# A change to a kernel

A Trainium2 kernel in Tile. Each change is traced through the code before it is run; then its result is given, and at the end why.

## The inputs

From the reference program:

~~~python
kernel_name = 'mk_gnn_resnorm_d4_gnn_r16_4814f0'
~~~

The reference program's inputs, by name, type and shape:

~~~text
x: float32 [3125, 256]
src: int32 [100000]
dst: int32 [100000]
L0_gnn_Wq: float32 [4, 256, 64]
L0_gnn_bq: float32 [4, 64]
L0_gnn_Wk: float32 [4, 256, 64]
L0_gnn_bk: float32 [4, 64]
L0_gnn_Wv: float32 [4, 256, 64]
L0_gnn_bv: float32 [4, 64]
L0_gnn_Wskip: float32 [4, 256, 64]
L0_gnn_bskip: float32 [4, 64]
L0_gnn_Wout: float32 [256, 256]
L0_gnn_bout: float32 [256]
L0_gnn_ln_g: float32 [256]
L0_gnn_ln_b: float32 [256]
L1_gnn_W: float32 [256, 256]
L1_gnn_a_src: float32 [4, 64]
L1_gnn_a_dst: float32 [4, 64]
L1_gnn_gat_b: float32 [256]
L1_gnn_ln1_g: float32 [256]
L1_gnn_ln1_b: float32 [256]
L1_gnn_W1: float32 [256, 512]
L1_gnn_b1: float32 [512]
L1_gnn_W2: float32 [512, 256]
L1_gnn_b2: float32 [256]
L1_gnn_ln2_g: float32 [256]
L1_gnn_ln2_b: float32 [256]
L2_gnn_w11: float32 [256, 256]
L2_gnn_b11: float32 [256]
L2_gnn_w12: float32 [256, 256]
L2_gnn_b12: float32 [256]
L2_gnn_w21: float32 [256, 256]
L2_gnn_b21: float32 [256]
L2_gnn_w22: float32 [256, 256]
L2_gnn_b22: float32 [256]
L3_gnn_W1: float32 [256, 256]
L3_gnn_b1: float32 [256]
L3_gnn_W2: float32 [256, 256]
L3_gnn_att_src: float32 [256]
L3_gnn_att_dst: float32 [256]
L3_gnn_b2: float32 [256]
~~~

## The kernel

This version passes the check below. Parts that the changes do not touch are left out, as marked.

~~~python
import heapq
from contextlib import ExitStack
import concourse.bass as bass
import concourse.tile as tile
from concourse import mybir
from concourse.bass import IndirectOffsetOnAxis
from concourse.act_sets import SETS
from concourse.masks import make_identity
F32 = mybir.dt.float32
F32R = mybir.dt.float32r
BF = mybir.dt.bfloat16
I32 = mybir.dt.int32
# ... lines 13 to 15 left out
PSUM = bass.MemoryType.PSUM
DRAM = bass.MemoryType.DRAM
N, D, E, H, HD = 3125, 256, 100000, 4, 64
P = 125
NT = 25
NP = 3126
CW = [500] * 6 + [126]
RW = [500] * 6 + [125]
NCH = 7
GR = 5
EPAD = 512
LEAD = 0.12
# ... lines 28 to 30 left out
BIG = 1e30
LOW, HIGH = -60.0, 20.0
SHARE = 3
def bcast_row(ap, n, parts=P):
    return bass.AP(tensor=ap.tensor, offset=ap.offset, ap=[[0, parts], [1, n]])
class Gnn:
    def __init__(self, tc, ctx, ins, out):
        self.tc, self.nc, self.ctx, self.out = tc, tc.nc, ctx, out
# ... lines 39 to 42 left out
        self.const = c = ctx.enter_context(tc.tile_pool(name="const", bufs=1))
        self.dram = d = ctx.enter_context(tc.tile_pool(name="dram", bufs=1, space=DRAM))
# ... lines 45 to 53 left out
        self.onef = c.tile([128, 128], F32, name="onef")
        nc.vector.memset(self.onef, 1.0)
        nc.vector.tensor_copy(self.ids[:, P:], self.onef[:P, :1])
# ... lines 57 to 59 left out
        nc.vector.memset(self.bigb, BIG)
        self.lnb = c.tile([128, 1], F32, name="lnb")
        nc.vector.memset(self.lnb, 2.0 ** -63)
        self.Ad = [d.tile([P, NT, CW[i]], F32, name=f"Ad{i}") for i in range(NCH)]
        self.k2d = d.tile([HD + 1, H, NP], F32, name="k2d")
# ... lines 65 to 67 left out
        self.bad = c.tile([128, 8], F32, name="bad")
        nc.vector.memset(self.bad, 0.0)
    def act_set(self, name):
        i = [s.name for s in SETS].index(name)
        nc = self.nc
        nc.scalar.add_instruction(mybir.InstLoadActFuncSet(
            name=nc.get_next_instruction_name(), engine=nc.scalar.engine, ins=[], outs=[], act_func_set_id=i))
    def pool(self, ctx, name, bufs, space=None, **kw):
# ... lines 76 to 86 stand in the diff
        smp = wk.tile([1, 782], I32, name="smp")
        nc.sync.dma_start(smp, bass.AP(tensor=dst.tensor, offset=dst.offset, ap=[[0, 1], [128, 782], [1, 1]]))
        srt = wk.tile([P, 801], I32, name="srt")
        nc.sync.dma_start(srt, bass.AP(tensor=dst.tensor, offset=dst.offset, ap=[[800, P], [1, 801]]))
        nc.gpsimd.iota(self.iota, pattern=[[1, P], [0, OH]], base=0, channel_multiplier=0,
                       allow_small_or_imprecise_dtypes=True)
        gv = wk.tile([P, 5], F32, name="gv")
        nc.gpsimd.iota(gv, pattern=[[GR * P, 5]], base=0, channel_multiplier=GR,
                       allow_small_or_imprecise_dtypes=True)
        nc.vector.memset(self.loT, 200.0)
        nc.vector.memset(self.coT, 200.0)
# ... lines 98 to 104 stand in the diff
        junk = wk.tile([P, 800], F32, name="junk")
        cc = wk.tile([P, 5], F32, name="cc")
        for q in range(5):
            nc.vector.tensor_scalar(junk[:, :782].rearrange("p (a b)->p a b", a=2), sb[:, :, :391],
                                    gv[:, q:q + 1], 0.0, op0=ALU.is_lt, op1=ALU.add, accum_out=cc[:, q:q + 1])
        base = wk.tile([P, 5], F32, name="base")
        nc.vector.tensor_scalar(base, cc, -1.0, 0.0, op0=ALU.add, op1=ALU.max)
        nc.vector.tensor_scalar(base, base, 128.0, None, op0=ALU.mult)
        bi = wk.tile([P, 5], I32, name="bi")
        nc.vector.tensor_copy(bi, base)
        ch = wk.tile([P, 5, 128], I32, name="ch")
# ... lines 116 to 118 left out
        yield 0.4
        cnt = wk.tile([P, 5], F32, name="cnt")
# ... lines 121 to 123 left out
        ri = wk.tile([P, 5], I32, name="ri")
        nc.vector.tensor_tensor(out=ri, in0=base, in1=cnt, op=ALU.add)
        de = wk.tile([P, 5, 257], I32, name="de")
        se = wk.tile([P, 5, 256], I32, name="se")
# ... lines 128 to 133 left out
        yield 0.7
        dl = wk.tile([P, 5, 257], F32, name="dl")
        for q in range(5):
            nc.vector.tensor_scalar(dl[:, q], de[:, q], gv[:, q:q + 1], None, op0=ALU.subtract)
        ov = wk.tile([P, 5], F32, name="ov")
        nc.vector.tensor_scalar(ov, dl[:, :, 256], float(GR), 0.0, op0=ALU.is_lt, op1=ALU.add,
                                accum_out=self.bad[:P, 0:1])
        sf = wk.tile([P, 5, 256], F32, name="sf")
        nc.vector.tensor_copy(sf, se)
        hi = wk.tile([P, 5, 256], F32, name="hi")
        nc.vector.tensor_scalar(hi, sf, 1.0 / P, 0.5 / P - 0.5, op0=ALU.mult, op1=ALU.add)
        nc.vector.tensor_copy(se, hi)
        nc.vector.tensor_copy(hi, se)
        lo, col = sf, wk.tile([P, 5, 256], F32, name="col")
        nc.vector.scalar_tensor_tensor(lo, hi, -float(P), sf, op0=ALU.mult, op1=ALU.add)
        nc.vector.scalar_tensor_tensor(col, dl[:, :, :256], float(NT), hi, op0=ALU.mult, op1=ALU.add)
# ... lines 150 to 156 stand in the diff
        yield 0.98
        dg = self.edge_pool.tile([P, 5, GR], F32, name="dg")
        for q in range(5):
            for d in range(GR):
                nc.vector.tensor_scalar(junk[:, :256], dl[:, q, :256], float(d), 0.0, op0=ALU.is_equal, op1=ALU.add,
                                        accum_out=dg[:, q, d:d + 1])
        degd = self.dram.tile([N], F32, name="degd")
        nc.sync.dma_start(degd.rearrange("(q p d) -> p q d", q=5, d=GR), dg)
        nc.sync.dma_start(self.deg, degd.rearrange("(t p) -> p t", p=P))
    def counts(self, dt, A):
        nc, L = self.nc, self.L
        q, r = divmod(dt, 5)
        def onehots(j, n):
            oh = []
            C = n + n % 2
            for T, nm in ((self.loT, "ol"), (self.coT, "oc")):
                o = L["ab"].tile([128, 2, P, OH], BF, name=nm)
                nc.vector.tensor_tensor(
                    out=o[:, :, :, :C], in0=self.iota[:, :, :C].unsqueeze(1).to_broadcast([128, 2, P, C]),
                    in1=T[:, q, :, r, j:j + C].unsqueeze(2).to_broadcast([128, 2, P, C]), op=ALU.is_equal)
# ... lines 177 to 180 left out
        yield
        for i, (j, n) in enumerate(parts):
# ... lines 183 to 185 left out
            pa = L["pb"].tile([128, 2, 512], F32, name="b")
# ... lines 187 to 190 left out
            for k in range((n + 3) // 4):
                m = min(4, n - 4 * k)
                o = GR * (j + 4 * k)
                nc.scalar.copy(A[:, :, o:o + GR * m], pa[:P, k, :m * P].rearrange("p (d h)->p h d", h=NT))
            yield
        c, o = divmod(dt, 4)
        nc.sync.dma_start(self.Ad[c][:, :, o * P:(o + 1) * P], A.bitcast(F32))
    def mask(self, A, h, B, ps, dg=None):
# ... lines 199 to 201 left out
        pt = ps.tile([128, 2, 4, 128], F32, name="pa")
        for u in range(n):
            nc.tensor.matmul(pt[:P, u // 4, u % 4, :P + 1], A[:, h + u], ids, start=True, stop=True)
        for k in range((n + 3) // 4):
            m = min(4, n - 4 * k)
            nc.scalar.activation(B[:, 4 * k * P:(4 * k + m) * P].rearrange("p (a b)->p a b", a=m), pt[:P, k, :m, :P], AF.Relu,
                                 bias=self.bigb[:P], scale=-BIG)
            if dg is not None:
# ... lines 210 to 233 stand in the diff
                nc.sync.dma_start(wk[:, b, :, t, :], self.Wk[b * 128:(b + 1) * 128].rearrange("p (h k) -> p h k", h=H))
# ... lines 235 to 325 stand in the diff
        n = RW[c] // P
        steps = n * (16 + 11)
        done = 0
        def masks(u):
            dt = 4 * c + u
            A = L["a1"].tile([P, NT, P], F32R if fast else F32, name="At")
            if fast:
                yield from self.counts(dt, A)
            else:
                nc.sync.dma_start(A, self.Ad[c][:, :, u * P:(u + 1) * P])
            yield
            B = L["bt"].tile([P, N], BF, name="Bt")
            dg = None if fast else L["sm"].tile([P, NT], F32, name="dg")
            for j in range(0, NT, 8):
                self.mask(A, j, B[:, j * P:min(j + 8, NT) * P], psm_view(L["pb"], "b"), dg)
                yield
            if not fast:
                nc.vector.tensor_reduce(self.deg[:, dt:dt + 1], dg, axis=AX.X, op=ALU.add)
            Bs[u] = B
        def queries():
            q1 = L["q"].tile([128, H, 500], F32R, name="q1")
            q2 = L["q"].tile([HD + 1, H, 500], F32R, name="q2")
# ... lines 348 to 354 stand in the diff
                    h = 2 * pr + j
                    for b in range(2):
                        for t in range(2):
                            nc.tensor.matmul(pq[t * HD:(t + 1) * HD, j, :w], L["wq"][:, b, h * HD:(h + 1) * HD], xt[:, b, :w],
                                             start=b == 0, stop=b == 1)
                    nc.scalar.activation(q1[:, h, :w], pq[:, j, :w], AF.Identity, bias=bq[:, h:h + 1])
                    nc.vector.scalar_tensor_tensor(q1[HD:, h, :w], pq[HD:, j, :w], bq[HD:, h:h + 1], q1[HD:, h, :w].bitcast(F32),
                                                   op0=ALU.add, op1=ALU.subtract)
                nc.scalar.copy(q2[:HD, 2 * pr:2 * pr + 2, :w], q1[:HD, 2 * pr:2 * pr + 2, :w])
                yield LEAD + 0.02
        Bs = {}
        xt = L["x"].tile([128, 2, 500], F32, name="xt")
        nc.sync.dma_start(xt[:, :, :w], self.xT.rearrange("(b p) n -> p b n", p=128)[:, :, o:o + w])
        if c == 0:
            for _ in queries():
                yield 0.0
        for _ in masks(0):
            done += 1
            yield LEAD * done / 11
        yield LEAD + 0.01
        if c:
            yield from queries()
        done = 11
        q1, q2 = q[c]
        for u in range(n):
            nxt = masks(u + 1) if u + 1 < n else iter(())
            mx = L["sm"].tile([P, H, 4], F32, name="mx")
            B = Bs.pop(u)
            for jp in range(4):
                for h in range(H):
                    ss = L["pb"].tile([128, 2, 512], F32, name="b")
                    k = 1 if jp == 3 else 2
                    for j in range(k):
                        cw = CW[2 * jp + j]
                        k0 = (2 * jp + j) * 500
                        self.mm(ss[:P, j, :cw], q1[:, h, u * P:(u + 1) * P], self.k1[:, h, k0:k0 + cw], start=True, stop=not (c == 0 and k == 2 and h % 2))
                    rw = RW[2 * jp]
                    s_, b_ = ss[:P, :k, :rw], B[:, jp * 1000:jp * 1000 + k * rw].rearrange("p (a b)->p a b", a=k)
                    if c == 0 and k == 2 and h % 2:
                        for j in range(k):
                            nc.tensor.matmul(ss[:P, j, :rw], self.idn, b_[:, j], start=False, stop=True)
                        sb = L["e"].tile([P, H, 500], F32, name="e").bitcast(BF)[:, 0, :].rearrange("p (a b)->p a b", a=k)
                        nc.scalar.copy(sb, s_)
                        nc.vector.tensor_scalar(sb, sb, 0.0, None, op0=ALU.add, op1=ALU.max, accum_out=mx[:, h, jp:jp + 1])
                    else:
                        nc.vector.tensor_tensor_reduce(out=s_, in0=s_, in1=b_, scale=1.0, scalar=-3e38,
                                                       op0=ALU.subtract, op1=ALU.max, accum_out=mx[:, h, jp:jp + 1])
                    done += 1
                    yield max(done / steps, LEAD + 0.02)
                    if h != 1:
                        for _ in nxt:
                            done += 1
                            yield max(done / steps, LEAD + 0.02)
                            break
            for _ in nxt:
                done += 1
                yield max(done / steps, LEAD + 0.02)
            m = L["sm"].tile([P, H], F32, name="m")
            nc.vector.tensor_reduce(m, mx, axis=AX.X, op=ALU.max)
# ... lines 414 to 420 stand in the diff
        self.nc.tensor.matmul(*args, **kw)
        if self.small:
            self.nc.tensor.matmul(*self.small.pop(0), start=True, stop=True)
    def flush(self):
        while self.small:
            self.nc.tensor.matmul(*self.small.pop(0), start=True, stop=True)
    def l0_attend(self, q, mT):
        nc, L = self.nc, self.L
        steps = [(c, s) for c in range(NCH) for s in range(NT)]
        ats, es, nums, accs = {}, {}, {}, {}
        def load(c, s):
# ... lines 432 to 438 stand in the diff
            at = ats.pop((c, s))
            k2 = L["ld"].tile([HD + 1, H, P], F32R, name="k2")
            nc.sync.dma_start(k2.bitcast(F32), self.k2d[:, :, s * P:(s + 1) * P])
            v = L["ld"].tile([P, D], F32, name="v", bufs=LAG + 2)
            nc.sync.dma_start(v, self.v0d[:, s])
            e = L["e"].tile([P, H, 500], F32, name="e")
            es[c, s] = e, v
            for pr in range(2):
                ss = L["pb"].tile([128, 2, 512], F32, name="b")
                for j in range(2):
                    h = 2 * pr + j
# ... lines 450 to 457 stand in the diff
                accs[c] = L["acc"].tile([P, H, 500], F32, name="acc")
            if s:
                acc, e = accs[c][:, :, :CW[c]], lambda s: es[c, s][0][:, :, :CW[c]]
                a, b, o = acc if s > 1 else e(0), e(s), acc
                for eng, x in ((nc.gpsimd, slice(0, 4)),) if c < NCH - 2 else ((nc.gpsimd, slice(0, 2)), (nc.vector, slice(2, 4))):
                    eng.tensor_tensor(out=o[:, x], in0=a[:, x], in1=b[:, x], op=ALU.add)
        def values(c, s, pr):
            w = CW[c]
            if (c, pr) not in nums:
                nums[c, pr] = L["pnum"].tile([128, 512], F32, name=f"num{pr}")
            e, v = es[c, s]
            for j in range(2):
                h = 2 * pr + j
                nc.tensor.matmul(nums[c, pr][j * HD:(j + 1) * HD, :w], v[:, h * HD:(h + 1) * HD], e[:, h, :w],
                                 start=s == 0, stop=s == NT - 1)
        def finish(c):
            w, n = CW[c], RW[c] // P
            m = L["m"].tile([128, 2, 500], F32, name="mT")
            for pr in range(2):
                nc.scalar.copy(m[:, pr, :w], nums[c, pr][:, :w])
            yield
            acc = accs.pop(c)
            dp = L["pb"].tile([128, 2, 512], F32, name="b")
            for u in range(n):
                for h in range(H):
                    self.small.append((dp[:P, 0, H * u + h:H * u + h + 1], acc[:, h, u * P:(u + 1) * P], self.onef[:P, :1]))
            yield
            self.flush()
            rec = L["sm"].tile([P, 4, H], F32, name="rec")
            nc.vector.tensor_scalar(rec[:, :n], dp[:P, 0, :n * H].rearrange("p (u h)->p u h", h=H), 1e-16, None, op0=ALU.add)
            nc.vector.reciprocal(rec[:, :n], rec[:, :n])
            yield
            rp = L["pb"].tile([128, 2, 512], F32, name="b")
            for u in range(n):
                for h in range(H):
                    self.small.append((rp[(h % 2) * HD:(h % 2 + 1) * HD, h // 2, u * P:(u + 1) * P],
                                       rec[:, u, h:h + 1].to_broadcast([P, HD]), self.idf[:P, :P]))
            yield
            self.flush()
            nc.vector.tensor_tensor(out=m[:, :, :n * P], in0=m[:, :, :n * P], in1=rp[:, :, :n * P], op=ALU.mult)
            mT[c] = m
        fin = None
        at = 1 + LEAD
        yield at
        for i in range(len(steps) + LAG):
            now = steps[i] if i < len(steps) else None
            if now:
                for x in steps[i:i + AHEAD + 1] if i == 0 else steps[i + AHEAD:i + AHEAD + 1]:
                    load(*x)
            ws = weights(*now) if now else iter(())
            for pr in range(2):
# ... lines 509 to 513 left out
                at += (0.5 if not now or now[0] < NCH - 1 else 0.13) / NT
                yield at
# ... lines 516 to 523 left out
        for _ in fin:
            pass
        yield at
    def l0_rest(self, c, mTs):
        nc, L = self.nc, self.L
        w = RW[c]
        mT = mTs[c]
        n = w // P
        xt = L["x"].tile([128, 2, 500], F32, name="xt")
        nc.sync.dma_start(xt[:, :, :w], self.xT.rearrange("(b p) n -> p b n", p=128)[:, :, c * 500:c * 500 + w])
        sk = L["pb"].tile([128, 2, 512], F32, name="b")
        for pr in range(2):
            for b in range(2):
                nc.tensor.matmul(sk[:, pr, :w], L["wsk"][:, b, pr * 128:(pr + 1) * 128], xt[:, b, :w], start=b == 0, stop=b == 1)
            nc.vector.scalar_tensor_tensor(mT[:, pr, :w], sk[:, pr, :w], L["bsk"][:, pr:pr + 1], mT[:, pr, :w], op0=ALU.add, op1=ALU.add)
        yield 0.05
        hs, xs, ms = {}, {}, {}
        def load(u):
            dt = c * 4 + u
            xs[u] = xn = L["n"].tile([P, D], F32, name="xn", bufs=3)
            nc.sync.dma_start(xn, self.x[dt * P:(dt + 1) * P])
            hs[u] = hh = L["n"].tile([P, D], F32, name="hh", bufs=5)
            nc.gpsimd.tensor_tensor(out=hh, in0=xn, in1=L["bo"], op=ALU.add)
            nc.gpsimd.tensor_tensor(out=xn, in0=xn, in1=L["lb"], op=ALU.add)
        def residual(u):
            hh = hs[u]
            po = L["pb"].tile([128, 2, 512], F32, name="b")
            for b in range(2):
                nc.tensor.matmul(po[:P, 0, :D], mT[:, b, u * P:(u + 1) * P], L["wo"][:, b], start=b == 0, stop=b == 1)
            nc.vector.tensor_tensor(out=hh, in0=po[:P, 0, :D], in1=hh, op=ALU.add)
            ms[u] = self.stats(L["n"], hh)
        def norm1(u):
            mv, hh = ms[u], hs[u]
            nc.vector.scalar_tensor_tensor(hh, hh, mv[:, 0:1], L["lg"], op0=ALU.subtract, op1=ALU.mult)
# ... lines 558 to 566 left out
        def turn(u):
            tr = L["pb"].tile([128, 2, 512], F32, name="b")
            for b in range(2):
                nc.tensor.transpose(tr[:, 0, b * 128:b * 128 + P], hs[u][:, b * 128:(b + 1) * 128], self.idf[:P, :P])
            hs[u] = L["n"].tile([128, 2, P], F32, name="hT", bufs=1)
            nc.scalar.copy(hs[u], tr[:, 0, :256].rearrange("p (b k)->p b k", b=2)[:, :, :P])
        def ahead(u):
            dt = c * 4 + u
            pv = L["pb"].tile([128, 2, 512], F32, name="b")
            for b in range(2):
                nc.tensor.matmul(pv[:P, 0, :D + 8], hs[u][:, b], L["ww"][:, b], start=b == 0, stop=b == 1)
            vv = L["n"].tile([P, D], F32, name="vv")
            nc.scalar.copy(vv, pv[:P, 0, :D])
            nc.scalar.copy(self.asd1[:, dt], pv[:P, 0, D:D + 8])
            nc.sync.dma_start(self.v1d[:, dt], vv)
        parts = (load, residual, norm1, norm2, turn, ahead)
        for t in range(n + 5):
            for k in range(5, -1, -1):
                if 0 <= t - k < n:
                    parts[k](t - k)
                    yield (t + (6 - k) / 6) / (n + 5)
    def flag(self, cols):
        nc = self.nc
        with ExitStack() as ctx:
            wk = self.pool(ctx, f"f_wk{self.nflag}", 1)
            ps = self.pool(ctx, f"f_ps{self.nflag}", 1, PSUM)
            n, k = cols.shape
            pf = ps.tile([1, k], F32, name="pf")
            nc.tensor.matmul(pf, self.onef[:n, :1], cols, start=True, stop=True)
            f = wk.tile([1, 1], F32, name="f")
# ... lines 597 to 601 left out
    def general_counts(self):
# ... lines 603 to 606 left out
        with ExitStack() as ctx:
            wk = self.pool(ctx, "gc_wk", 1)
            lp = self.pool(ctx, "gc_lp", 4)
            ps = self.pool(ctx, "gc_ps", 2, PSUM)
            z = wk.tile([P, 2501], F32, name="z")
# ... lines 612 to 618 left out
            off, hi, a, b = (wk.tile([128, J], F32, name=n) for n in ("off", "hi", "a", "b"))
            it = wk.tile([128, J], I32, name="it")
# ... lines 621 to 636 left out
            pt = wk.tile([128, 1], F32, name="pt")
            nc.gpsimd.iota(pt, pattern=[[0, 1]], base=TOT, channel_multiplier=1, allow_small_or_imprecise_dtypes=True)
            past = wk.tile([128, J], F32, name="past")
            nc.vector.tensor_scalar(past, off, -1.0, pt, op0=ALU.mult, op1=ALU.add)
            nc.vector.tensor_scalar(b, b, N - 0.5, None, op0=ALU.is_gt)
            nc.vector.tensor_tensor(out=a, in0=b, in1=past, op=ALU.mult)
            nc.vector.tensor_tensor(out=off, in0=off, in1=a, op=ALU.add)
            low = wk.tile([128, 128], F32, name="low")
# ... lines 645 to 648 left out
            for j in range(J):
                pr = ps.tile([128, 128], F32, name="pr")
                nc.tensor.matmul(pr, off[:, j:j + 1].to_broadcast([128, 128]), self.idf, start=True, stop=True)
# ... lines 652 to 664 left out
            for c in range(NCH):
                n = NT * CW[c]
                g0 = P * NT * 500 * c
                nc.sync.dma_start(self.Ad[c].rearrange("p t w -> p (t w)"),
                                  G[g0:g0 + P * n].rearrange("(p n) o -> p (n o)", p=P))
    def stats(self, pool, h, bufs=None):
        nc = self.nc
        st = pool.tile([P, 6], F32, name="st", bufs=bufs)
        mv = pool.tile([P, 2], F32, name="mv", bufs=bufs)
# ... lines 674 to 678 left out
    def ln_res_ln(self, pool, h, g, res, out):
        nc = self.nc
        mv = self.stats(pool, h)
        nc.vector.scalar_tensor_tensor(h, h, mv[:, 0:1], g, op0=ALU.subtract, op1=ALU.mult)
        nc.vector.scalar_tensor_tensor(h, h, mv[:, 1:2], res, op0=ALU.mult, op1=ALU.add)
        mv = self.stats(pool, h)
        nc.vector.tensor_scalar(out, h, mv[:, 0:1], mv[:, 1:2], op0=ALU.subtract, op1=ALU.mult)
    def select(self, pool):
# ... lines 687 to 689 left out
        for h in range(H):
            nc.vector.memset(sel[32 * h:32 * h + 1, h // 2, (h % 2) * HD:(h % 2 + 1) * HD], 1.0)
            nc.vector.memset(sel[32 * h:32 * h + 1, 2], 1.0)
        return sel
    def load_w(self, pool, w, name, cols=D):
        t = pool.tile([128, w.shape[0] // 128, cols], F32, name=name)
        self.nc.sync.dma_start(t, w.rearrange("(b p) f -> p b f", p=128))
        return t
    def load_col(self, pool, b, name):
        t = pool.tile([128, b.shape[0] // 128], F32, name=name)
        self.nc.sync.dma_start(t, b.rearrange("(b p) -> p b", p=128))
        return t
    def load_row(self, pool, b, name):
        t = pool.tile([P, b.shape[0]], F32, name=name)
        self.nc.sync.dma_start(t, bcast_row(b, b.shape[0]))
        return t
    def transpose_nodes(self, ps, x, xT, o):
        nc = self.nc
        pt = ps.tile([128, 2, 128], F32, name="tr")
        for b in range(2):
            nc.tensor.transpose(pt[:, b, :P], x[:, b * 128:(b + 1) * 128], self.idf[:P, :P])
        nc.scalar.copy(xT[:, :, o:o + P], pt[:, :, :P])
    def natural(self, ps, mT, u, tag="tr"):
        pt = ps.tile([P, D], F32, name=tag)
        for b in range(2):
            self.nc.tensor.transpose(pt[:, b * 128:(b + 1) * 128], mT[:, b, u * P:(u + 1) * P], self.idf)
        return pt
    def head_weights(self, wp, ps, wT, ab, n, name):
        nc = self.nc
        wt = self.load_w(wp, wT, name + "T")
        av = self.load_w(wp, ab, name + "v", n)
        wa = wp.tile([128, 2, n], F32, name=name)
        for i in range(2):
            pa = ps.tile([128, n], F32, name="pwa")
            for b in range(2):
                nc.tensor.matmul(pa, wt[:, b, i * 128:(i + 1) * 128], av[:, b], start=b == 0, stop=b == 1)
            nc.vector.tensor_copy(wa[:, i], pa)
        return wa
    def load_at(self, ap, c, s, loops):
        nc = self.nc
        w = CW[c]
        at = ap.tile([P, 5, 500], F32, name="at")
        nc.sync.dma_start(at[:, :, :w], self.Ad[c][:, s:s + 5])
        if loops:
            for dt in range(max(s, 4 * c), min(s + 5, 4 * c + RW[c] // P)):
# ... lines 735 to 738 left out
    def log_counts(self, pool, at):
        nc = self.nc
        z = pool.tile(list(at.shape), F32, name="z")
        nc.scalar.activation(z, at, AF.Relu, bias=self.bigb[:P], scale=-BIG)
        nc.scalar.activation(at, at, AF.Ln, bias=self.lnb[:P])
        nc.gpsimd.tensor_tensor(out=at, in0=at, in1=z, op=ALU.subtract)
        return at
    def gat(self, nh, asd, vp, guard, epilogue):
        nc = self.nc
        with ExitStack() as ctx:
            wp = self.pool(ctx, f"gg_w{nh}", 1)
            u1, u2 = (wp.tile([P, nh, NP], F32, name=n) for n in ("u1", "u2"))
            as2 = wp.tile([P, NT, nh], F32, name="as2")
            a_s, a_d = asd[:, :, :nh], asd[:, :, nh:]
            nc.vector.tensor_scalar(as2, a_s, 0.2, None, op0=ALU.mult)
            with ExitStack() as ctx2:
                xp = self.pool(ctx2, f"gg_x{nh}", 1)
                bp = self.pool(ctx2, f"gg_b{nh}", 2)
                ps = self.pool(ctx2, f"gg_ps{nh}", 2, PSUM)
                mx = xp.tile([P, NT, nh], F32, name="mx")
                row = xp.tile([P, 1, NP], F32, name="row")
                junk = xp.tile([P, 500], BF, name="junk")
                for h in range(nh):
                    self.spread(ps, asd[:, :, h:h + 1], row)
                    for dt in range(NT):
                        A = bp.tile([P, NT, P], F32, name="At", bufs=1)
                        c, o = divmod(dt, 4)
                        nc.sync.dma_start(A, self.Ad[c][:, :, o * P:(o + 1) * P])
                        m7 = bp.tile([P, 7], F32, name="m7")
                        B = bp.tile([P, N], BF, name="Bt", bufs=1)
                        for j in range(0, NT, 8):
                            self.mask(A, j, B[:, j * P:min(j + 8, NT) * P], psm_view(ps, "mb"))
                        for j in range(7):
                            wj = RW[j]
                            nc.vector.tensor_tensor_reduce(out=junk[:, :wj], in0=row[:, 0, j * 500:j * 500 + wj], in1=B[:, j * 500:j * 500 + wj],
                                                           scale=1.0, scalar=-3e38, op0=ALU.subtract, op1=ALU.max,
# ... lines 775 to 779 left out
                t = xp.tile([P, NT, nh], F32, name="t")
                nc.vector.tensor_tensor(out=t, in0=a_d, in1=mx, op=ALU.subtract)
                self.spread(ps, t, u1)
                nc.vector.scalar_tensor_tensor(t, a_d, 0.2, mx, op0=ALU.mult, op1=ALU.subtract)
                self.spread(ps, t, u2)
            def weight(ep, at, c, s, h):
                w, o = CW[c], 500 * c
                e = ep.tile([P, 500], F32, name="e")
# ... lines 788 to 791 left out
                nc.scalar.activation(e[:, :w], e[:, :w], AF.Exp)
                return e
            self.gat_attend(ctx, nh, vp, weight, guard, epilogue)
    def spread(self, ps, cols, rows):
        nc = self.nc
        nh = cols.shape[2]
        nc.vector.memset(rows[:, :, N:], 0.0)
        for h in range(nh):
            for t in range(0, NT, 4):
                n = min(4, NT - t)
                pt = ps.tile([P, 4, P], F32, name="spr")
                for k in range(n):
                    nc.tensor.matmul(pt[:, k], cols[:, t + k, h:h + 1].to_broadcast([P, P]), self.idf[:P, :P], start=True, stop=True)
                nc.scalar.copy(rows[:, h, t * P:(t + n) * P], pt[:, :n].rearrange("p a b -> p (a b)"))
    def gat_attend(self, ctx, nh, vp, weight, guard, epilogue):
        nc = self.nc
        ap = self.pool(ctx, f"g_a{nh}", 1)
        ep = self.pool(ctx, f"g_e{nh}", 6)
        tp = self.pool(ctx, f"g_t{nh}", 1)
        psn = self.pool(ctx, f"g_psn{nh}", 1, PSUM)
        psm = self.pool(ctx, f"g_psm{nh}", 2, PSUM)
        sel = self.select(tp)
        for c in range(NCH):
            w, rw = CW[c], RW[c]
            num = [psn.tile([128, 512], F32, name=f"num{b}") for b in range(2)]
            den = psn.tile([128, 512], F32, name="den")
            dl = []
            for s in range(NT):
                if s % 5 == 0:
                    at = self.load_at(ap, c, s, True)
                    self.log_counts(ap, at[:, :, :w])
                for h in range(nh):
                    e = weight(ep, at, c, s, h)
                    dl.append((s, h, e))
                    first, last = s == 0, s == NT - 1
                    if nh == 1:
                        for b in range(2):
                            nc.tensor.matmul(num[b][:, :w], vp[:, s, b * 128:(b + 1) * 128], e[:, :w], start=first, stop=last)
                    elif h % 2:
                        for j in range(2):
                            k = h - 1 + j
                            nc.tensor.matmul(num[h // 2][j * HD:(j + 1) * HD, :w], vp[:, s, k * HD:(k + 1) * HD],
                                             dl[-2 + j][2][:, :w], start=first, stop=last)
                if len(dl) == 4 or s == NT - 1:
                    for s_, h, e in dl:
                        q = h if nh > 1 else s_ % 4
                        nc.tensor.matmul(den[32 * q:32 * q + 32, :w], self.onef[:P, :32], e[:, :w],
# ... lines 839 to 842 left out
            mT = tp.tile([128, 2, 500], F32, name="mT")
            rb = tp.tile([128, 500], F32, name="rb")
            for b in range(2):
# ... lines 846 to 849 left out
                nc.vector.tensor_tensor(out=mT[:, b, :rw], in0=num[b][:, :rw], in1=rb[:, :rw], op=ALU.mult)
            epilogue(c, mT, psm)
    def layer1_general(self):
        nc = self.nc
        with ExitStack() as ctx:
            wp = self.pool(ctx, "l1_w", 1)
            w1 = self.load_w(wp, self.l1_W1, "w1", 2 * D)
            w2 = self.load_w(wp, self.l1_W2, "w2")
            b1 = self.load_col(wp, self.l1_b1, "b1")
            gb, g1, n1, b2, g2, n2 = (self.load_row(wp, getattr(self, "l1_" + n), n)
                                      for n in ("gat_b", "ln1_g", "ln1_b", "b2", "ln2_g", "ln2_b"))
            vp = wp.tile([P, NT, D], F32, name="vp")
# ... lines 862 to 864 left out
            def epilogue(c, mT, psm):
# ... lines 866 to 871 left out
                for k in range(RW[c] // P):
# ... lines 873 to 877 left out
                    pt = self.natural(psm, mT, k, "m")
                    nc.vector.tensor_tensor(out=t, in0=pt, in1=t, op=ALU.add)
                    mv = self.stats(np_, t)
                    nc.vector.scalar_tensor_tensor(t, t, mv[:, 0:1], g1, op0=ALU.subtract, op1=ALU.mult)
# ... lines 882 to 885 left out
                    nc.scalar.copy(yT[:, :, k * P:(k + 1) * P], pt[:, :, :P])
# ... lines 887 to 893 left out
                for k in range(RW[c] // P):
# ... lines 895 to 901 left out
                    nc.sync.dma_start(self.x2[dt * P:(dt + 1) * P], t)
# ... lines 903 to 913 left out
    def dense_T(self, ps, w, hT, out, width, bias, tag="m"):
        nc = self.nc
        for i in range(2):
            p = ps.tile([128, 512], F32, name=tag)
# ... lines 918 to 920 left out
    def dense_N(self, ps, hT, k, w, n=D, tag="m"):
        p = ps.tile([P, 512], F32, name=tag)[:, :n]
# ... lines 923 to 925 left out
    def layers23_general(self):
        nc = self.nc
        with ExitStack() as ctx:
            wp = self.pool(ctx, f"l23_w", 1)
# ... lines 930 to 933 left out
            psg = self.pool(ctx, f"l23_psg", 2, PSUM)
# ... lines 935 to 943 left out
            for c in range(NCH):
                xT = tp.tile([128, 2, 500], F32, name="xT")
# ... lines 946 to 958 left out
                hT = tp.tile([128, 2, 500], F32, name="xT")
# ... lines 960 to 972 left out
                hT = tp.tile([128, 2, 500], F32, name="xT")
# ... lines 974 to 992 left out
    def gcn(self, wp, tp, np_, ap, psg, psm, x, dinv):
# ... lines 994 to 996 left out
        ww = wp.tile([128, 2, D + 2], F32, name="ww")
        nc.sync.dma_start(ww[:, :, :D], self.l3_W2.rearrange("(b p) f -> p b f", p=128))
        wa = self.head_weights(wp, psm_view(psm), self.l3_W2T, self.l3_av, 2, "wa")
# ... lines 1000 to 1008 left out
            aT = tp.tile([128, 2, 500], F32, name="xT")
# ... lines 1010 to 1021 left out
    def gat3_general(self):
        nc = self.nc
        with ExitStack() as ctx:
            wp = self.pool(ctx, "l3_w", 1)
# ... lines 1026 to 1046 left out
    def next(self):
        t, _, f, a = heapq.heappop(self.todo)
# ... lines 1049 to 1063 left out
            at = self.A.tile([P, 5, 500], F32R, name="at")
# ... lines 1065 to 1078 left out
    def mt(self):
        self.nm += 1
        return self.M[self.nm % len(self.M)].tile([128, 512], F32, name="m")
    def split_w(self, w, name, pool, bufs=1):
        nc = self.nc
        b, n = w.shape[0] // 128, w.shape[1]
        t = self.S.tile([128, 1024], F32, name="mT")[:, :b * n].rearrange("p (b f) -> p b f", b=b)
        nc.sync.dma_start(t, w.rearrange("(b p) f -> p b f", p=128))
        return self.parts(t, pool, name, bufs)
    def parts(self, t, pool, name, bufs=1):
# ... lines 1089 to 1097 left out
        t = self.S.tile([128, 1024], F32, name="mT")[:1, :n]
# ... lines 1099 to 1135 left out
        nc.scalar.activation(r, u, AF.Exp, scale=-0.8)
        nc.scalar.activation(u, u, AF.Exp)
        nc.scalar.activation(om, om, AF.Exp, scale=0.8)
# ... lines 1139 to 1148 left out
    def chain(self):
        nc = self.nc
        self.todo, self.done, self.now, self.t0, self.ntodo, self.nm = [], set(), 0.0, -100.0, 0, 0
        self.nblock, self.blocks = 0, {}
        with ExitStack() as ctx:
            pool = lambda ctx, name, space=None, side=None: self.pool(ctx, name, 1, space, side=side, reuse_waits="tile")
            self.K, self.S = pool(ctx, "c_k"), pool(ctx, "c_s")
            deep = lambda ctx, name, n: self.pool(ctx, name, n, reuse_waits="tile")
# ... lines 1157 to 1166 left out
            pg = self.pool(ctx, "c_pg", 2, PSUM, reuse_waits="tile")
# ... lines 1168 to 1178 left out
    def layer1(self, R, B, ps):
# ... lines 1180 to 1193 left out
        es, om3s, num = {}, {}, {}
# ... lines 1195 to 1209 left out
        def bank(c, n):
            if (c, n) not in num:
                num[c, n] = ps.tile([128, 512], F32, name=n)
# ... lines 1213 to 1258 left out
    def epilogue1(self, c, R, mT, ds, w1, w2, b1, rows):
# ... lines 1260 to 1270 left out
        def load(k):
            dt = 4 * c + k
            xs[k] = R.tile([P, D], F32, name="xr", bufs=5)
            nc.sync.dma_start(xs[k], self.x1[dt * P:(dt + 1) * P])
            hs[k] = R.tile([P, D], F32, name="hh", bufs=5)
            nc.gpsimd.tensor_tensor(out=hs[k], in0=xs[k], in1=rows["gat_b"], op=ALU.add)
# ... lines 1277 to 1369 left out
    def layer23(self, pool, right, B, pg):
# ... lines 1371 to 1373 left out
        def load(dt):
            if dt < NT:
                self.need(1, dt)
                X[dt] = B.tile([P, D], F32, name="x", bufs=6)
                nc.sync.dma_start(X[dt], self.x2[dt * P:(dt + 1) * P])
# ... lines 1379 to 1382 left out
        def prepare(l):
# ... lines 1384 to 1393 left out
            ww = (self.l2_w11, self.l2_w12), (self.l2_w21, self.l2_w22), (self.l3_W1, self.l3_W2)
# ... lines 1395 to 1400 left out
        L = {"X": (xh, xl)}
# ... lines 1402 to 1443 left out
    def head_weights3(self, B):
        nc = self.nc
        wt = self.S.tile([128, 1024], F32, name="mT")[:, :2 * D].rearrange("p (b f) -> p b f", b=2)
        nc.sync.dma_start(wt, self.l3_W2T.rearrange("(b p) f -> p b f", p=128))
        av = self.load_w(B, self.l3_av, "av", 2)
        wa = B.tile([128, 2, 2], F32, name="wav")
# ... lines 1450 to 1455 left out
    def epilogue2(self, l, c, g, L):
# ... lines 1457 to 1512 left out
        def load(k):
            dt = 4 * c + k
            xs[k] = self.R.tile([P, D], F32, name="x", bufs=4)
            nc.sync.dma_start(xs[k], self.x2[dt * P:(dt + 1) * P])
# ... lines 1517 to 1553 left out
    def layer3(self, B, pg, ps):
# ... lines 1555 to 1589 left out
        num, den = {}, {}
        for i in range(len(steps) + 3):
# ... lines 1592 to 1602 left out
            if 2 <= i < len(steps) + 2:
                c, s = steps[i - 2]
                if s == 0:
                    num[c] = [pg.tile([128, 512], F32, name=f"g{b}") for b in range(2)]
# ... lines 1607 to 1619 left out
    def epilogue3(self, c, num, ds, b2):
# ... lines 1621 to 1636 left out
        def load(k):
            dt = 4 * c + k
            xs[k] = self.R.tile([P, D], F32, name="x", bufs=4)
            nc.sync.dma_start(xs[k], self.x3[dt * P:(dt + 1) * P])
# ... lines 1641 to 1663 left out
def interleave(gens):
    at = {g: 0.0 for g in gens}
    while at:
        g = min(at, key=at.get)
        try:
            at[g] = next(g)
        except StopIteration:
            del at[g]
class psm_view:
    def __init__(self, pool, tag="m"):
        self.pool, self.tag = pool, tag
    def tile(self, shape, dt, name=None):
        return self.pool.tile(shape, dt, name=self.tag)
def gnn(tc, ins, out, dbg=None):
    with ExitStack() as ctx:
        g = Gnn(tc, ctx, ins, out)
        g.x1, g.x2, g.x3 = (g.dram.tile([N, D], F32, name=f"x{i}") for i in (1, 2, 3))
# ... lines 1681 to 1729 left out
~~~

## The check

Each version is built for the chip and then run in the instruction-level simulator with its race detector on. The run must end, and the outputs must be finite and agree with the reference within bounds. A version can fail by a data race, a semaphore race, a deadlock, NaN or inf, wrong values, a read of memory that it has not written, or a refusal by the build. The simulator fills memory that was never written with NaN and refuses most reads of bytes that still belong to an earlier tile. Tile gives a tile its slot at its first write; tiles of one tag take their slots in the order in which the code first writes them, while other ready work may be reordered; a deadlock over slots is found when the kernel is built.

## Change 1, to the kernel above

~~~diff
--- before.py
+++ after.py
@@ -76,11 +76,9 @@
         if space is not None:
             kw["space"] = space
         return ctx.enter_context(self.tc.tile_pool(name=name + self.tag, bufs=bufs, **kw))
-    def edges(self, ctx):
+    def edges(self, wk, ps):
         nc, c = self.nc, self.const
         src, dst = self.src, self.dst
-        wk = self.pool(ctx, "e_wk", 1)
-        ps = self.pool(ctx, "e_ps", 1, PSUM)
         self.loT = self.edge_pool.tile([128, 5, 2, 5, 26], BF, name="loT")
         self.coT = self.edge_pool.tile([128, 5, 2, 5, 26], BF, name="coT")
         self.iota = self.edge_pool.tile([128, P, OH], BF, name="iota")
@@ -98,7 +96,7 @@
         yield 0.1
         smf = wk.tile([1, 782], F32, name="smf")
         nc.vector.tensor_copy(smf, smp)
-        sb = ps.tile([P, 2, 512], F32, name="sb")
+        sb = ps.tile([128, 2, 512], F32, name="b")[:P]
         for h in range(2):
             nc.tensor.matmul(sb[:, h, :391], self.onef[:1, :P], smf[:, h * 391:(h + 1) * 391],
                              start=True, stop=True)
@@ -150,7 +148,7 @@
         nc.vector.tensor_scalar(col, col, -1.0, 200.0, op0=ALU.max, op1=ALU.min)
         for q in range(5):
             for s_, d_ in ((lo, self.loT), (col, self.coT)):
-                pt = ps.tile([128, 2, P], F32, name="pt", bufs=2)
+                pt = ps.tile([128, 2, 512], F32, name="b")[:, 0, :2 * P].rearrange("p (b k)->p b k", b=2)
                 for b in range(2):
                     nc.tensor.transpose(pt[:, b], s_[:, q, b * 128:(b + 1) * 128], self.idf[:P, :P])
                 nc.scalar.copy(d_[:, q, :, :, :25], pt.rearrange("p b (r k)->p b r k", r=5))
@@ -210,24 +208,18 @@
                 nc.scalar.copy(dg[:, h + 4 * k:h + 4 * k + m], pt[:P, k, :m, P])
     def layer0(self, fast):
         with ExitStack() as ctx:
-            tag = "f" if fast else "g"
-            kp = self.kp = self.pool(ctx, f"l0_k{tag}", 1)
+            self.tag = "" if fast else "g"
+            kp = self.kp = self.pool(ctx, "l0_k", 1)
             self.k1 = kp.tile([128, H, NP], F32R, name="k1")
-            if fast:
-                self.edge_pool = self.pool(ctx, "edge", 1)
-            with ExitStack() as ctx2:
-                gens = [self.l0_project(ctx2, tag)]
-                if fast:
-                    gens.insert(0, self.edges(ctx2))
-                interleave(gens)
+            self.act_set("natural_log_exp_and_others")
             if not fast:
+                with ExitStack() as ctx2:
+                    for _ in self.l0_project(self.pool(ctx2, "p_w", 1), self.pool(ctx2, "p_x", 2), self.pool(ctx2, "p_ps", 2, PSUM)):
+                        pass
                 self.general_counts()
-            self.l0_main(fast, tag)
-    def l0_project(self, ctx, tag):
-        nc = self.nc
-        wp = self.pool(ctx, f"p_w{tag}", 1)
-        xp = self.pool(ctx, f"p_x{tag}", 2)
-        ps = self.pool(ctx, f"p_ps{tag}", 2, PSUM)
+            self.l0_main(ctx, fast)
+    def l0_project(self, wp, xp, ps):
+        nc = self.nc
         wk = wp.tile([128, 2, H, 2, HD], F32, name="wk")
         for b in range(2):
             for t in range(2):
@@ -235,91 +227,86 @@
         bk = wp.tile([128, H], F32, name="bk")
         for t in range(2):
             nc.sync.dma_start(bk[t * HD:(t + 1) * HD], self.bk.rearrange("(h k) -> k h", h=H))
+        wv = self.load_w(wp, self.Wv, "wv")
+        bv = self.load_row(wp, self.bv, "bv")
+        mone = wp.tile([128, 128], F32, name="mone")
+        nc.vector.memset(mone, -1.0)
         ones = self.k2d[HD:HD + 1].rearrange("o h n -> o (h n)")
         n = H * NP // 128
-        nc.sync.dma_start(ones[:, :n * 128].rearrange("o (p f) -> (o p) f", f=128), self.onef[:n])
-        nc.sync.dma_start(ones[:, n * 128:], self.onef[:1, :H * NP - n * 128])
+        nc.sync.dma_start(ones[:, :n * 128].rearrange("o (p f) -> (o p) f", f=128), mone[:n])
+        nc.sync.dma_start(ones[:, n * 128:], mone[:1, :H * NP - n * 128])
         for c in range(NCH):
             w, o = CW[c], c * 500
             xt = xp.tile([128, 2, 500], F32, name="xt")
             nc.sync.dma_start(xt[:, :, :w], self.xT.rearrange("(b p) n -> p b n", p=128)[:, :, o:o + w])
             k2 = xp.tile([HD, H, 500], F32R, name="k2")
             for h in range(H):
-                pk = ps.tile([128, 512], F32, name="pk")
+                pk = ps.tile([128, 2, 512], F32, name="b")[:, 0]
                 for b in range(2):
                     nc.tensor.matmul(pk[:, :w], wk[:, b, h].rearrange("p t k -> p (t k)"), xt[:, b, :w],
                                      start=b == 0, stop=b == 1)
                 nc.scalar.activation(self.k1[:, h, o:o + w], pk[:, :w], AF.Identity, bias=bk[:, h:h + 1])
                 nc.vector.scalar_tensor_tensor(k2[:, h, :w], pk[:HD, :w], bk[:HD, h:h + 1],
                                                self.k1[:HD, h, o:o + w].bitcast(F32), op0=ALU.add, op1=ALU.subtract)
+                yield (c + (h + 1) / 9) / NCH
             nc.sync.dma_start(self.k2d[:HD, :, o:o + w], k2[:, :, :w].bitcast(F32))
-            yield (c + 1) / NCH
-        self.wa = self.kp.tile([128, 2, 8], F32, name="wa1")
-        nc.vector.tensor_copy(self.wa, self.head_weights(wp, psm_view(ps, "pk"), self.l1_WT, self.l1_av, 8, "wa"))
-    def l0_values(self):
-        nc, L = self.nc, self.L
-        m = L["m"].tile([128, 1000], F32, name="mT")
-        wv, bv = m[:, :2 * D].rearrange("p (b f) -> p b f", b=2), m[:P, 2 * D:3 * D]
-        nc.sync.dma_start(wv, self.Wv.rearrange("(b p) f -> p b f", p=128))
-        nc.sync.dma_start(bv, bcast_row(self.bv, D))
-        x2 = L["acc"].tile([128, 2, 2, 500], F32, name="acc")
-        def load(c):
-            nc.sync.dma_start(x2[:, c % 2, :, :RW[c]], self.xT.rearrange("(b p) n -> p b n", p=128)[:, :, c * 500:c * 500 + RW[c]])
-        load(0)
-        for c in range(NCH):
-            if c + 1 < NCH:
-                load(c + 1)
-            xt = x2[:, c % 2]
+            yield (c + 5 / 9) / NCH
             for u in range(RW[c] // P):
-                pv = L["pb"].tile([128, 2, 512], F32, name="b")
+                pv = ps.tile([128, 2, 512], F32, name="b")
                 for b in range(2):
                     nc.tensor.matmul(pv[:P, 0, :D], xt[:, b, u * P:(u + 1) * P], wv[:, b], start=b == 0, stop=b == 1)
-                v = L["n"].tile([P, D], F32, name="vv")
-                nc.scalar.copy(v, pv[:P, 0, :D])
-                nc.gpsimd.tensor_tensor(out=v, in0=v, in1=bv, op=ALU.add)
+                v = xp.tile([P, D], F32, name="vv")
+                nc.vector.tensor_tensor(out=v, in0=pv[:P, 0, :D], in1=bv, op=ALU.add)
                 nc.sync.dma_start(self.v0d[:, 4 * c + u], v)
-                yield (4 * c + u + 1) / NT
-    def l0_main(self, fast, tag):
-        nc = self.nc
-        with ExitStack() as ctx:
-            L = self.L = {}
-            self.small = []
-            for n, b in (("w", 1), ("ab", 2), ("a1", 1), ("bt", 2), ("q", 2), ("x", 1), ("ld", 2), ("z", 1), ("e", 3), ("acc", 1), ("m", 1), ("n", 2), ("sm", 2)):
-                L[n] = self.pool(ctx, f"m_{n}{tag}", b)
-            for n, b in (("b", 3), ("num", 1)):
-                L["p" + n] = self.pool(ctx, f"mp_{n}{tag}", b, PSUM)
-            self.act_set("natural_log_exp_and_others")
-            wp = L["w"]
-            wq = self.load_w(wp, self.Wq, "wq")
-            bq = wp.tile([128, H], F32, name="bq")
-            for t in range(2):
-                nc.sync.dma_start(bq[t * HD:(t + 1) * HD], self.bq.rearrange("(h k) -> k h", h=H))
-            nc.vector.tensor_scalar(bq, bq, 0.125, None, op0=ALU.mult)
-            nc.vector.tensor_scalar(wq, wq, 0.125, None, op0=ALU.mult)
-            L["wq"], L["bq"] = wq, bq
-            L["wsk"], L["wo"] = self.load_w(wp, self.Wskip, "wsk"), self.load_w(wp, self.Wout, "wo")
-            L["bsk"] = self.load_col(wp, self.bskip, "bsk")
-            for n, v in (("bo", self.bout), ("lg", self.ln_g), ("lb", self.ln_b)):
-                L[n] = self.load_row(wp, v, n)
-            ww = L["ww"] = wp.tile([128, 2, D + 8], F32, name="ww")
-            nc.sync.dma_start(ww[:, :, :D], self.l1_W.rearrange("(b p) f -> p b f", p=128))
-            nc.vector.tensor_copy(ww[:, :, D:], self.wa)
-            if fast:
-                za = wp.tile([P, NT], F32, name="za")
-                nc.vector.memset(za, 0.0)
-                nc.sync.dma_start(self.Ad[6][:, :, P:], za.unsqueeze(2))
-            q = {}
-            mT = {}
-            def stream(part, start, length):
-                for c in range(NCH):
-                    yield start(c)
-                    for f in part(c):
-                        yield start(c) + length(c) * f
-            interleave([self.l0_values(),
-                        stream(lambda c: self.l0_rest(c, mT), lambda c: c + LEAD + (2.18 if c < NCH - 2 else 2.06),
-                               lambda c: 0.86 if c < NCH - 2 else 0.2),
-                        self.l0_attend(q, mT),
-                        stream(lambda c: self.l0_max(c, fast, q), lambda c: c, lambda c: 1.0)])
+                yield (c + (6 + u) / 9) / NCH
+        self.wa = self.kp.tile([128, 2, 8], F32, name="wa1")
+        nc.vector.tensor_copy(self.wa, self.head_weights(wp, psm_view(ps, "b"), self.l1_WT, self.l1_av, 8, "wa"))
+    def l0_main(self, ctx, fast):
+        nc = self.nc
+        L = self.L = {}
+        self.small = []
+        self.edge_pool = self.pool(ctx, "edge", 1)
+        def pools(l, **kw):
+            for n, b in l:
+                L[n] = self.pool(ctx, f"m_{n}", b, **kw)
+        pools((("w", 1), ("x", 1), ("sm", 2), ("n", 2)))
+        for n, b in (("b", 3), ("num", 1)):
+            L["p" + n] = self.pool(ctx, f"mp_{n}", b, PSUM)
+        if fast:
+            with ExitStack() as ctx2:
+                wk, xp = self.pool(ctx2, "p_w", 1), self.pool(ctx2, "p_x", 2)
+                interleave([self.edges(wk, L["pb"]), self.l0_project(wk, xp, L["pb"])])
+        pools((("ab", 2), ("a1", 1), ("bt", 2), ("q", 2), ("ld", 2), ("e", 3), ("acc", 1), ("m", 1)), reuse_waits="tile")
+        wp = L["w"]
+        wq = self.load_w(wp, self.Wq, "wq")
+        bq = wp.tile([128, H], F32, name="bq")
+        for t in range(2):
+            nc.sync.dma_start(bq[t * HD:(t + 1) * HD], self.bq.rearrange("(h k) -> k h", h=H))
+        nc.vector.tensor_scalar(bq, bq, 0.125, None, op0=ALU.mult)
+        nc.vector.tensor_scalar(wq, wq, 0.125, None, op0=ALU.mult)
+        L["wq"], L["bq"] = wq, bq
+        L["wsk"], L["wo"] = self.load_w(wp, self.Wskip, "wsk"), self.load_w(wp, self.Wout, "wo")
+        L["bsk"] = self.load_col(wp, self.bskip, "bsk")
+        for n, v in (("bo", self.bout), ("lg", self.ln_g), ("lb", self.ln_b)):
+            L[n] = self.load_row(wp, v, n)
+        ww = L["ww"] = wp.tile([128, 2, D + 8], F32, name="ww")
+        nc.sync.dma_start(ww[:, :, :D], self.l1_W.rearrange("(b p) f -> p b f", p=128))
+        nc.vector.tensor_copy(ww[:, :, D:], self.wa)
+        if fast:
+            za = wp.tile([P, NT], F32, name="za")
+            nc.vector.memset(za, 0.0)
+            nc.sync.dma_start(self.Ad[6][:, :, P:], za.unsqueeze(2))
+        q = {}
+        mT = {}
+        def stream(part, start, length):
+            for c in range(NCH):
+                yield start(c)
+                for f in part(c):
+                    yield start(c) + length(c) * f
+        interleave([stream(lambda c: self.l0_rest(c, mT), lambda c: c + LEAD + (2.18 if c < NCH - 2 else 2.06),
+                           lambda c: 0.86 if c < NCH - 2 else 0.2),
+                    self.l0_attend(q, mT),
+                    stream(lambda c: self.l0_max(c, fast, q), lambda c: c, lambda c: 1.0)])
     def l0_max(self, c, fast, q):
         nc, L = self.nc, self.L
         w, o = CW[c], c * 500
@@ -348,7 +335,7 @@
             q[c] = q1, q2
             bq = L["bq"]
             if w > n * P:
-                nc.vector.memset(q2[HD:HD + 1, :, N - o:w].bitcast(F32), -BIG)
+                nc.vector.memset(q2[HD:HD + 1, :, N - o:w].bitcast(F32), BIG)
             for pr in range(2):
                 pq = L["pb"].tile([128, 2, 512], F32, name="b")
                 for j in range(2):
@@ -414,7 +401,7 @@
             no = L["sm"].tile([P, H], F32, name="no")
             nc.vector.tensor_scalar(no, m, -0.5 * BIG, -2.0 * BIG, op0=ALU.is_lt, op1=ALU.mult)
             nm = L["sm"].tile([P, H], F32R, name="nm")
-            nc.vector.tensor_tensor(out=nm, in0=no, in1=m, op=ALU.subtract)
+            nc.vector.tensor_tensor(out=nm, in0=m, in1=no, op=ALU.subtract)
             for h in range(H):
                 nc.sync.dma_start(q2[HD:HD + 1, h, u * P:(u + 1) * P].bitcast(F32), nm[:, h:h + 1].bitcast(F32))
     def mm(self, *args, **kw):
@@ -432,7 +419,7 @@
             w = CW[c]
             at = L["ld"].tile([P, 500], F32, name="at", bufs=AHEAD + 2)
             nc.sync.dma_start(at[:, :w], self.Ad[c][:, s])
-            ats[c, s] = self.log_counts(L["z"], at[:, :w])
+            ats[c, s] = at[:, :w]
         def weights(c, s):
             w = CW[c]
             q1, q2 = q[c]
@@ -450,8 +437,8 @@
                     self.mm(ss[:P, j, :w], self.k1[:, h, s * P:(s + 1) * P], q1[:, h, :w], start=True, stop=False)
                     self.mm(ss[:P, j, :w], k2[:, h], q2[:, h, :w], start=False, stop=True)
                 ep = e[:, 2 * pr:2 * pr + 2, :w]
-                nc.vector.scalar_tensor_tensor(ep, ss[:P, :, :w], 80.0, at.unsqueeze(1).to_broadcast([P, 2, w]), op0=ALU.min, op1=ALU.add)
-                nc.scalar.activation(ep, ep, AF.Exp)
+                nc.scalar.activation(ss[:P, :, :w], ss[:P, :, :w], AF.Exp)
+                nc.vector.scalar_tensor_tensor(ep, ss[:P, :, :w], BIG, at.unsqueeze(1).to_broadcast([P, 2, w]), op0=ALU.min, op1=ALU.mult)
                 yield
         def add(c, s):
             if s == 1:
~~~

### Trace

1. The diff, hunk by hunk.
 - `edges` takes `wk, ps` instead of opening its own pools.
 - `sb` becomes a tag `b` tile `[128, 2, 512]` cut to 125 partitions. `pt` becomes the first 250 columns of a tag `b` tile.
 - `layer0` sets `self.tag`, loads the table set early, and runs `l0_project` separately when not fast.
 - `l0_project` uses tag `b`, writes -1 to row HD of `k2d`, and now writes `v0d`. `l0_values` is removed.
 - `l0_main` opens `edge`, `w`, `x`, `sm`, `n` and PSUM first, then the short-lived `p_w`, `p_x`, then the rest with `reuse_waits="tile"`. Pool `z` is gone.
 - `l0_max` flips the sign of row HD of `q2` in the memset and in `nm`.
 - `l0_attend` drops `log_counts`: Exp in place in PSUM, then min with BIG and multiply by `at`.

2. PSUM total. Tag `b` has 3 slots of 2 banks, which is 6. Pool `num` holds `num0` and `num1`, 1 bank each. That is 8 of 8. The fast branch of `l0_main` now opens no other PSUM pool. The general branch opens `p_ps` with 2 slots of 2 banks inside `ctx2`, closed before `general_counts` and before `l0_main`. The banks fit.

3. `sb`: `sb[:, h, :391]` writes banks 0 and 1 of its slot, 1564 bytes each. The five `tensor_scalar` reads take `sb[:, :, :391]`, exactly the written bytes. No yield stands between the matmuls and those reads, and no other `b` tile is requested there, so no slot cycle can form.

4. `pt`: `[:, 0, :2 * P].rearrange("p (b k)->p b k", b=2)` gives 2 x 125 columns with step 125, 1000 bytes, one bank. `pt[:, 1]` starts at byte 500, a multiple of 4. The two fp32 transposes accumulate nothing, so the second one's clearing of bits leaves the first one's data, as the Trainium skill's PSUM page says. The copy reads `p b r k` with r=5, k=25, all written.

5. Could tag `b`, shared by two generators, deadlock? `pk` is written by two matmuls, then read by ACT and DVE, all before the yield. `pv` is written, then read by DVE before the yield. In `edges` each `pt` is finished inside its trip. Neither of the two generators holds one `b` tile while first writing another, so three slots are sufficient for them. `head_weights` asks for `[128, 8]` through `psm_view(ps, "b")`; a tag's slot is sized to its largest tile, so the small one fits.

6. Do the merged `p_w` names collide with bufs=1? Printed tiles of `edges` are smp, srt, gv, smf, junk, cc, base, bi, ch, cnt, ri, de, se, dl, ov, sf, hi, col. `l0_project` has wk, bk, wv, bv, mone, waT, wav, wa. None match. A few lines of `edges` are left out and are not guessed at.

7. The row of constants: n = 4*3126//128 = 97, 97*128 = 12416, remainder 88. `mone[:97]` and `mone[:1, :88]` are inside `[128, 128]`, and the memset covers the tile before the DMA. Row HD is now -1 throughout.

8. Signs. Formerly 1 * (no - m). Now `in0=m, in1=no` gives m - no, times -1 gives no - m. For a destination without edges m is about -1e30 and no = -2e30; m - no = 1e30, product -1e30, as before. The pad column: memset BIG times -1 is -BIG. The only printed reader of `k2d` is `k2` in `weights`, and `l0_max` uses only `k1` and `q1`. Every user of the row changed together.

9. `v0d`: c=0 writes tiles 0 to 3, c=3 writes 12 to 15, c=6 has RW 125, so u=0 writes 24. That makes 25 of NT. `xt[:, b, u * P:(u + 1) * P]` at u=3 ends at 500, loaded since w=500; at c=6 it ends at 125 of 126. DVE adds one PSUM operand and `bv` in SBUF, legal. The attend loads `self.v0d[:, s]` now follow all writes in code order, so Tile records the dependence. Yield fractions rise 1/9..4/9, 5/9, 6/9..9/9.

10. Attend arithmetic. `nc.scalar.activation(ss..., ss..., AF.Exp)` reads and writes fp32 PSUM, legal for ScalarE, over `[:P, :, :w]`, all written by the matmuls. DVE then reads `ss` from PSUM and `at` from SBUF, only one PSUM tensor. For an edge the score minus m is about at most 0, times the count: the old exp(s + ln A). For a non-edge, min(exp, 1e30) * 0 = 0, even if the Exp overflowed to inf. Could that inf be counted as a failure on the way? It needs a non-edge score more than 88 above the row's edge maximum; the scale of the inputs is left out, but `wq` is scaled by 0.125, an attention scale of 1/8, so this is not expected. The min removes inf before the multiply, so no inf * 0 arises. A destination without edges gives exp(-1e30) = 0, then 0 * 0, and 1e-16 guards the denominator.

11. Column 125 of chunk 6: `za` still zeroes `Ad[6][:, :, P:]` in the fast path before the attend loads, and `q2` holds BIG there, so e = 0 * 0. No unwritten bytes enter.

12. `at` lifetime: after the first trip AHEAD+1 tiles are loaded; trip i loads one more before `weights(i)` is emitted, and there are AHEAD+2 slots. Removing `log_counts` only removes accesses. Do `load` calls still follow the `Ad` writes in code order? The attend and `l0_max` times are unchanged, and `l0_values` influenced no other generator's times in `interleave`. The order between the three remaining streams is kept.

13. Slots in the main phase: `acc` and `m` lose their `l0_values` user, so chunk 0's accumulator has one tile fewer to wait for. `vv` in `n` is now used only by `ahead`. No wait another stream needed is lost; the waits that the data needs come from the accesses that Tile sees.

14. Pools. `w`, `x`, `sm`, `n` lie below `p_w`/`p_x` and get most tiles after those close. If a pool's size were fixed at opening this would break; but addresses are assigned at scheduling, and `kp` already received `wa1` after later pools were open. `ab` to `m` wait per tile where they reuse the closed pools' bytes, a setting that `chain` already uses. A tile of `ab` or `a1` over `junk` or `dl` then waits for their readers. A lost wait would be a race, but no line shows one.

15. Space. Main phase: the same pools minus `z` (2000 bytes), so less than before. Project phase: `edges` tiles about 46 KB, project weights about 10 KB, `p_x` 2*(4000+8000+1024) = 26 KB, beneath them `k1` 50016 bytes and about 36 KB of edge, w, x, sm, n. About 168 KB plus const, well under 208 KiB.

16. Table set: `act_set` now precedes the projection. Identity and Copy are filler in every set by the ScalarE page, and Exp is in this set. Activations of `general_counts`, if any, are left out.

17. `self.tag` is "" or "g", giving distinct names such as `m_w` and `m_wg`. `edge` in the general path is an empty pool; `ab` already was one there. The pool signature forwards `reuse_waits`.

18. Weighing. No fault was found. The riskiest new access is a main-phase tile over bytes of the closed `p_w`/`p_x`, closed by the waits for the users of its own bytes, which `reuse_waits="tile"` keeps. The next is Exp without the clamp, closed by the min with BIG before the multiply. Hidden tags and builder treatment of pools remain as residual risk. The forecast is a pass.

Verdict before the run: it passes the check (chance of passing: 82 in 100).

### Result

The version produced NaN or inf.

~~~text
NonfiniteError: dt.float32@b_1744_set:[[1024, 125], [512, 2], [1, 500]]_acted has 5 nonfinite elements, 0.004%
~~~

## Trying a fix

Step 10 raised this overflow and dismissed it. The message's `b` tile, 125 by 2 by 500, is `ss` after the change's Exp; 5 of 125000 elements, 0.004%, are nonfinite because Exp precedes the clamp at `BIG`. The repair clamps `ss` at 80.0 before Exp, as the replaced line did.

~~~diff
--- before.py
+++ after.py
@@ -438,4 +438,5 @@
                     self.mm(ss[:P, j, :w], k2[:, h], q2[:, h, :w], start=False, stop=True)
                 ep = e[:, 2 * pr:2 * pr + 2, :w]
+                nc.vector.tensor_scalar(ss[:P, :, :w], ss[:P, :, :w], 80.0, None, op0=ALU.min)
                 nc.scalar.activation(ss[:P, :, :w], ss[:P, :, :w], AF.Exp)
                 nc.vector.scalar_tensor_tensor(ep, ss[:P, :, :w], BIG, at.unsqueeze(1).to_broadcast([P, 2, w]), op0=ALU.min, op1=ALU.mult)
~~~

Exp now sees at most 80 and returns at most about 5.5e34, which is finite in fp32; edge scores lie near or below 0 and are unchanged, and non-edges still become 0. The added VectorE pass reads and writes fp32 PSUM in place, needs no tile or bank, and Tile orders it between the matmuls and Exp. A later fault hidden by this stop, in left-out lines or reused pool bytes, remains the main risk. Chance of passing: 86 in 100.

The patched version passed the check.

The pass confirms that bounding the exponent removes the nonfinite values; it was not run on a chip. The patch cures the fault and keeps the multiplication by raw counts. It gives up one thing: each head pair needs another VectorE pass over `ss`, and Exp waits for it. The inputs are not printed, so the overflowing pairs themselves were not inspected.

## Why change 1 failed

In the exponent, score minus m, m is the maximum over a destination's edges only. A source and destination without an edge have no such bound, and fp32 exp overflows above about 88.7.

The rule that decides is the check's: an inf is a failure where Exp writes it, whatever a later instruction makes of it. Before the change, `op0=ALU.min` with 80.0 stood in front of Exp and kept every exponent bounded.

On a chip the inf would likely be harmless: the code's min turns it into 1e30, and 1e30 * 0 = 0. Not run on a chip.

The trace in hindsight. Step 10 went wrong. It asked "Could that inf be counted as a failure on the way?", found the right condition, and closed it with "`wq` is scaled by 0.125 ... so this is not expected". A factor of 1/8 bounds nothing without the input scale. The removed `80.0, ... op0=ALU.min` stood directly before Exp, and its removal called for the suspicion to stay open. Step 18 then repeated that the later min closes it, although that min reads what Exp has already written. The patched version keeps that min and adds the one that was missing in front.

A smaller point: step 10's "old exp(s + ln A)" is right for an edge up to rounding, but it leaves out that the old clamp came first and that `lnb` adds 2.0 ** -63 inside the logarithm. Step 15's totals rest on a sum that leaves out omitted tiles.

To carry over. When a change moves a clamp from before an Exp to after it, bound the exponent for the masked elements too, since a maximum over edges does not bound the non-edges and this check inspects the Exp's own output.
